# A change to a kernel

A Trainium2 kernel in raw Bass for eight cores. Each change is traced through the code before it is run; then its result is given, and at the end why.

## The inputs

From the reference program:

~~~python
kernel_name = 'mk_prb_d1_jaxref_1024_7dd415'
def setup_inputs(seed: int = 0):
    np.random.seed(seed)
    _w = jnp.asarray
    def _L0_attn_setup():
        import jax, jax.numpy as jnp
        from jax import lax
        import numpy as np
        import math
        EMBED_DIM = 1024
        NUM_HEADS = 16
        REDUCTION = 2
        key = jax.random.key(seed)
        ks = jax.random.split(key, 11)
        B, N, C = (2, 4096, EMBED_DIM)
        s = 1.0 / math.sqrt(C)
        return {'x': jax.random.normal(ks[0], (B, N, C), jnp.float32), 'q_w': jax.random.normal(ks[1], (C, C), jnp.float32) * s, 'q_b': jax.random.normal(ks[2], (C,), jnp.float32) * s, 'k_w': jax.random.normal(ks[3], (C, C), jnp.float32) * s, 'k_b': jax.random.normal(ks[4], (C,), jnp.float32) * s, 'v_w': jax.random.normal(ks[5], (C, C), jnp.float32) * s, 'v_b': jax.random.normal(ks[6], (C,), jnp.float32) * s, 'conv_w': jax.random.normal(ks[7], (C, 1, 3), jnp.float32) * 0.5, 'conv_b': jax.random.normal(ks[8], (C,), jnp.float32) * 0.1, 'out_w': jax.random.normal(ks[9], (C, C), jnp.float32) * s, 'out_b': jax.random.normal(ks[10], (C,), jnp.float32) * s}
    _L0_attn_in = _L0_attn_setup()
    def _L0_ffn_setup():
        import jax, jax.numpy as jnp
        import numpy as np
        EPS = 1e-08
        def _ternary_linear(x, w):
            alpha = jnp.mean(jnp.abs(w))
            w_t = jnp.sign(w) * (jnp.abs(w) > 0.5 * alpha).astype(w.dtype)
            w_q = w + jax.lax.stop_gradient(w_t - w)
            d = x.shape[-1]
            rms = jnp.sqrt(jnp.sum(x * x, axis=-1, keepdims=True)) / jnp.sqrt(jnp.asarray(d, x.dtype))
            x_norm = x / (rms + EPS)
            return jnp.einsum('bsd,fd->bsf', x_norm, w_q)
        key = jax.random.key(seed)
        k1, k2, k3 = jax.random.split(key, 3)
        d_model, d_ff = (1024, 4096)
        B, S = (4, 4096)
        x = jax.random.normal(k1, (B, S, d_model), dtype=jnp.float32)
        w_up = jax.random.normal(k2, (d_ff, d_model), dtype=jnp.float32) * 0.02
        w_down = jax.random.normal(k3, (d_model, d_ff), dtype=jnp.float32) * 0.02
        return {'x': x, 'w_up': w_up, 'w_down': w_down}
    _L0_ffn_in = _L0_ffn_setup()
    _d = {
        "L0_attn_x": _L0_attn_in["x"],
        "L0_attn_q_w": _L0_attn_in["q_w"],
        "L0_attn_q_b": _L0_attn_in["q_b"],
        "L0_attn_k_w": _L0_attn_in["k_w"],
        "L0_attn_k_b": _L0_attn_in["k_b"],
        "L0_attn_v_w": _L0_attn_in["v_w"],
        "L0_attn_v_b": _L0_attn_in["v_b"],
        "L0_attn_conv_w": _L0_attn_in["conv_w"],
        "L0_attn_conv_b": _L0_attn_in["conv_b"],
        "L0_attn_out_w": _L0_attn_in["out_w"],
        "L0_attn_out_b": _L0_attn_in["out_b"],
        "L0_ffn_w_up": _L0_ffn_in["w_up"],
        "L0_ffn_w_down": _L0_ffn_in["w_down"],
    }
    _x0 = _d["L0_attn_x"]
    _d["L0_attn_x"] = jax.random.normal(jax.random.fold_in(jax.random.key(seed), 1), (2, 8192, 1024), dtype=_x0.dtype)
    del _x0
    return _d
~~~

## The kernel

This version passes the check below. Parts that the changes do not touch are left out, as marked.

~~~python
import numpy as np
import ml_dtypes
from contextlib import ExitStack
import concourse.bass as bass
import concourse.mybir as mybir
from concourse.bass_utils import run_bass_kernel_spmd
F32 = mybir.dt.float32
BF16 = mybir.dt.bfloat16
FP8 = mybir.dt.float8e4
AF = mybir.ActivationFunctionType
ALU = mybir.AluOpType
AX = mybir.AxisListType
S, NQ, D, H, F = 8192, 2048, 1024, 16, 4096
CKV, QTS = 512, 512
G = D // 128
FG = F // 128
KV = S // 2
KVG = KV // 128
NCH = KV // CKV
NQT = NQ // QTS
QSUB = QTS // 128
DH = D // H
SCALE = 1.0 / float(np.sqrt(DH))
NB = 4
UR = 128 * NB
NU = S // UR
NOWN = NQ // UR
NGR = NU // 2
UW = 640
NJ = CKV // 128
WT = 1024
NPT = 4
NTERN = 64
NBLK = G * NQT
VW = 192
KVW = KV + KVG * VW
NCYC = NBLK * KVG // 2
CPB = KVG // 2
BAT = 4
NBAT = FG // BAT
def w_tile(w, width, it):
    rows, cols = w.shape
    if cols >= width:
        r, c = divmod(it, cols // width)
        return (w[r * 128:(r + 1) * 128, c * width:(c + 1) * width],
                [[width, 128], [1, width]])
    rpt = 128 * (width // cols)
    return (w[it * rpt:(it + 1) * rpt, :].rearrange("(a p) c -> p a c", p=128),
            [[width, 128], [cols, rpt // 128], [1, cols]])
def wait_all(eng, pairs):
    for s, v in pairs:
        eng.wait_ge(s, v)
POS = (3, 1, 4, 2)
SUB = (1, 3, 0, 2)
FRONT = ([("Q", 0), ("Q", 1), ("K", 0), ("V", 0), ("Q", 2), ("Q", 3)]
         + [(k, n) for n in range(1, NGR) for k in ("K", "V")])
FIRST = {kn: 8 * i for i, kn in enumerate(FRONT)}
NACC = 8 * len(FRONT)
KST = {kn: 2 * i for i, kn in enumerate([kn for kn in FRONT if kn[0] != "V"])}
NKST = 2 * len(KST)
KUSE = "".join(2 * kn[0] for kn in KST)
NFRONT, NTB = 36, 3
JOB_AT = NFRONT * [-1]
_at = 1.0
for _j in range(NFRONT, 2 * NTERN):
    if 7 <= _at % (CPB * NQT) < 13:
        _at += 13 - _at % (CPB * NQT)
    JOB_AT.append(int(_at))
    _at += 1.6 if _j < NTERN + 8 else 1.2
UP_TILE = [(t % 8) * 4 + t // 8 for t in range(32)]
WORK = [("thr", 0, 0, 1), ("thr", 0, 1, 1), ("r1", 0, 0, NB)]
for _u in range(NOWN):
    WORK += [("up", _u, fc, G) for fc in range(FG)]
    WORK += [("dn0", _u, 0, FG - 1), ("ss", _u, 0, QSUB), ("dn", _u, 0, 1)]
    for _i in range(1, 8):
        if _i == 4 and _u + 1 < NOWN:
            WORK.append(("r1", _u + 1, 0, NB))
        WORK.append(("dn", _u, _i, FG))
GROUPS = [w[:3] for w in WORK if w[0] != "dn0"]
GR = {w: r for r, w in enumerate(GROUPS)}
def lay_out(rate):
    made, end, squares = [0] * NCYC, {}, {}
    wait_sq, pos, done, credit, burst = [], 0, 0, 0.0, {}
    for c in range(NCYC):
        for _ in range(1 if c % CPB < 3 or c < JOB_AT[-1] else 2):
            if wait_sq and wait_sq[0][0] <= c:
                squares[wait_sq.pop(0)[1:]] = c
        credit = min(credit + rate, rate + 1.0)
        left = burst.get(c, 12 if c % CPB == CPB - 1 else int(credit))
        while left and pos < len(WORK):
            kind, u, i, mm = WORK[pos]
            if kind == "thr":
                ready = JOB_AT[32 * i + 31] + 1
            elif kind == "r1":
                ready = 4
            elif kind == "up" and u == 0:
                ready = JOB_AT[NTERN + 8 * (i // 8) + 7] + 1
            elif kind == "dn0" and u == 0:
                ready = JOB_AT[-1] + 1
            elif kind == "ss":
                last = (u, FG - 1)
                ready = squares[last] + 1 if last in squares else NCYC
# ... lines 103 to 109 left out
            if done == mm:
                if kind != "dn0":
                    end[kind, u, i] = c
                if kind == "up" and i % BAT == BAT - 1:
                    burst[c + 2] = 22
                    wait_sq += [(c + 3, u, f) for f in range(i - BAT + 1, i + 1)]
# ... lines 116 to 118 left out
MADE, END, SQUARES = next(x for x in (lay_out(2.0 + 0.1 * k) for k in range(100)) if x)
LAST_UP = END["up", NOWN - 1, FG - 1]
def build_nc():
    nc = bass.Bass("TRN2", target_bir_lowering=False)
    def din(name, shape):
        return nc.dram_tensor(name, shape, F32, kind="ExternalInput")
    x_rot = din("x_rot", [S, D])
    x_halo = din("x_halo", [NOWN, D])
    qwT_in = din("qwT", [D, D]); q_b = din("q_b", [128, G])
    kwT_in = din("kwT", [D, D]); k_b = din("k_b", [128, G])
    vwT_in = din("vwT", [D, D]); v_b = din("v_b", [128, G])
    owT_in = din("owT", [D, D]); out_b = din("out_b", [1, D])
    conv_w = din("conv_w", [128, 3 * G]); conv_b = din("conv_b", [128, G])
    wupT_in = din("wupT", [D, F])
    wdnT_in = din("wdnT", [F, D])
    y = nc.dram_tensor("y", [NQ, D], F32, kind="ExternalOutput")
    ident_in = nc.dram_tensor("ident", [128, 128], BF16, kind="ExternalInput")
    xo_sc = nc.dram_tensor("xo_sc", [D, NQ], BF16)
    q_sc = nc.dram_tensor("q_sc", [D, NQ], BF16)
    kt_sc = nc.dram_tensor("kt_sc", [D, KV], BF16)
    vp_sc = nc.dram_tensor("vp_sc", [D, KVG * VW], BF16)
    at_sc = nc.dram_tensor("at_sc", [D, NQ], BF16)
    yp_sc = nc.dram_tensor("yp_sc", [NQ, D], F32)
    es = ExitStack()
    def sb(name, shape, dt, scope=es):
        return scope.enter_context(nc.sbuf_tensor(name, shape, dt))
    def sem(name):
        return es.enter_context(nc.semaphore(name))
    def sems(name, n):
        return [sem(f"{name}{i}") for i in range(n)]
    qb_sb = sb("qb_sb", [128, G], F32)
    kb_sb = sb("kb_sb", [128, G], F32)
    vb_sb = sb("vb_sb", [128, G], F32)
# ... lines 152 to 165 left out
    qwT = sb("qwT_sb", [128, G * D], BF16, scope_f)
    kwT = sb("kwT_sb", [128, G * D], BF16, scope_f)
    vwT = sb("vwT_sb", [128, G * D], BF16, scope_f)
    xnT = [sb(f"xnT{i}", [128, G * 2 * UW], BF16, scope_f) for i in range(2)]
    xdT = [sb(f"xdT{i}", [128, G * CKV], BF16, scope_f) for i in range(2)]
# ... lines 171 to 186 left out
    PTW = [sb(f"ptw{i}", [128, 1024], BF16) for i in range(NPT)]
# ... lines 188 to 210 left out
    pW3 = es.enter_context(nc.psum_tensor("pw3", [128, 1024], F32))
    pG, pH = pW3[:, 0:512], pW3[:, 512:1024]
    scope_t = ExitStack()
    pT = [scope_t.enter_context(nc.psum_tensor(f"pt{i}", [128, 1024], BF16))
          for i in range(2)]
    scope_t.close()
    pW = [es.enter_context(nc.psum_tensor(f"pw{i}", [128, 1024], F32))
# ... lines 218 to 222 left out
    pO = ps[0:4]
    d_w, d_small, d_x = sems("d_w", 4), sem("d_small"), sems("d_x", 3)
    d_x0, d_halo = sems("d_x0", NB), sem("d_halo")
    v_const, d_obc = sem("v_const"), sem("d_obc")
# ... lines 227 to 247 left out
    SMALL = 6 * 16
    def n_slot(n, slot, of=2):
        return (n - slot + of - 1) // of
    def stored(k):
        return ((d_qst if KUSE[k] == "Q" else d_kst)[k % 3], 16 * KUSE[k % 3:k + 1:3].count(KUSE[k]))
    front_end = ([(a_norm, NU * NB), (p_tp, NU * NB), (v_ev, NU * NB), (g_s3, NU), (a_tap, G * NGR),
                  (v_conv, G * NGR), (p_acc, NACC), (a_acc, NACC),
                  (d_xo[0], 32), (d_xo[1], 32)]
                 + [stored(k) for k in range(NKST - 3, NKST)]
                 + [(d_vst[i], 16 * n_slot(2 * NGR, i, 3)) for i in range(3)])
    def kept(blk):
        return CPB * (blk + 1) > LAST_UP
    STORED = [blk for blk in range(NBLK) if not kept(blk)]
    ATTN_IN = 16 * len({blk // NQT for blk in STORED})
    def dn_read(k):
        u, j = divmod(k, QSUB)
        return max(END["dn", u, 2 * j + 1], END["ss", u, 0] + 2)
    def job_tile(j):
        wi, it = divmod(j % NTERN, 32)
        return wi, UP_TILE[it] if j >= NTERN and wi == 0 else it
    w_pair = (wupT_in, wdnT_in)
    def sub_rows(t, u, a):
        return t[u * UR:(u + 1) * UR, :].rearrange("(p a) c -> p a c", a=NB)[:, a, :]
    def sp_program(e):
        for a in range(NB):
            e.dma_start(out=xbuf[0][:, a * D:(a + 1) * D], in_=sub_rows(x_rot, 0, a)).then_inc(d_x0[a], 16)
        e.dma_start(out=ident_sb[:, :], in_=ident_in[:, :]).then_inc(d_small, 16)
        e.dma_start(out=xh, in_=x_halo[:, :]).then_inc(d_halo, 16)
        for vec, t in ((conv_w, cw_sb), (conv_b, cb_sb), (q_b, qb_sb), (k_b, kb_sb), (v_b, vb_sb)):
            e.dma_start(out=t[:, :], in_=vec[:, :]).then_inc(d_small, 16)
        e.dma_start(out=xbuf[1][:, :],
                    in_=x_rot[UR:2 * UR, :].rearrange("(p a) c -> p (a c)", a=NB)).then_inc(d_x[1], 16)
        def own_rows(u):
            n, ul = divmod(u, 2)
            e.wait_ge(v_ev, NB * (u + 1))
            e.dma_start(out=xo_sc[0:D, u * UR:(u + 1) * UR].rearrange("(g p) c -> p g c", p=128),
                        in_=bass.AP(xnT[n % 2], ul * UW + 128, [[G * 2 * UW, 128], [2 * UW, G], [1, UR]])
                        ).then_inc(d_xo[n % 2], 16)
        for u in range(2, NU):
            if u == 2:
                e.wait_ge(a_hn, 1)
            else:
                e.wait_ge(a_norm, NB * (u - 2))
            e.dma_start(out=xbuf[u % 3][:, :],
                        in_=x_rot[u * UR:(u + 1) * UR, :].rearrange("(p a) c -> p (a c)", a=NB)
                        ).then_inc(d_x[u % 3], 16)
            if u in (3, 4):
                own_rows(u - 3)
            elif u == 6:
                own_rows(2)
                own_rows(3)
        def front_tile(j):
            b = j % 5
            if j >= 5:
                e.wait_ge(v_abs, j - 4)
            elif b < 3:
                e.wait_ge(a_norm, NB * 14)
            else:
                e.wait_ge(a_norm, NB * 15)
            src_w, ap = w_tile(wupT_in, WT, j) if j < 32 else w_tile(wdnT_in, WT, j - 32)
            e.dma_start(out=bass.AP(xbuf[1 if b < 3 else 2], (1, 2, 3, 0, 1)[b] * WT, [[NB * D, 128]] + ap[1:]),
                        in_=src_w).then_inc(d_fl[b], 16)
        for j in range(10):
            front_tile(j)
        e.wait_ge(p_tp, NU * NB)
# ... lines 313 to 315 left out
        for n in range(NGR):
            if n == 5:
                for j in range(10, 18):
                    front_tile(j)
            elif n == 6:
                for j in range(18, 26):
                    front_tile(j)
            elif n == 7:
                for j in range(26, NFRONT):
                    front_tile(j)
            e.wait_ge(*stored(KST["K", n]))
            e.dma_start(out=ktg[0][:, n * CKV:(n + 1) * CKV],
                        in_=kt_sc[0:128, n * CKV:(n + 1) * CKV]).then_inc(d_kv0[n], 16)
            for k in (2 * n, 2 * n + 1):
                e.wait_ge(d_vst[k % 3], 16 * (k // 3 + 1))
# ... lines 331 to 333 left out
        def pair(g):
            if g == 1:
                e.wait_ge(v_abs, NFRONT)
            else:
                e.wait_ge(p_av, (g - 1) * NQT * KVG)
            for src, t in ((kt_sc, ktg), (q_sc, qg), (vp_sc, vg)):
                e.dma_start(out=t[g % 2][:, :], in_=src[g * 128:(g + 1) * 128, :]).then_inc(d_kv[g % 2], 16)
        def weight_tile(j):
            k = j - NFRONT
            if k >= NTB:
                if j < NTERN + NTB:
                    e.wait_ge(v_abs, j - NTB + 1)
                else:
                    e.wait_ge(v_tern, j - NTB - NTERN + 1)
            wi, it = job_tile(j)
            src_w, ap = w_tile(w_pair[wi], WT, it)
            e.dma_start(out=bass.AP(twb[k % NTB], 0, ap), in_=src_w).then_inc(d_tl[k % NTB], 16)
        def unit_rows(u):
            if u >= 1:
                e.wait_ge(p_f, GR["up", u - 1, FG - 1] + 1)
            e.dma_start(out=bass.AP(xf, 0, [[G * QTS, 128], [QTS, G], [1, QTS]]),
                        in_=xo_sc[0:D, u * QTS:(u + 1) * QTS].rearrange("(g p) c -> p g c", p=128)
                        ).then_inc(d_xf, 16)
        def rows_of_x(k):
            u, j = divmod(k, QSUB)
            if k < 2:
                e.wait_ge(v_tern, NTERN)
            else:
                e.wait_ge(d_yp[k % 2], 16 * (k // 2))
            e.dma_start(out=xo[k % 2][:, :], in_=sub_rows(x_rot, u, SUB[j])).then_inc(d_xo2[k % 2], 16)
        unit_rows(0)
        e.dma_start(out=obc[:, :], in_=bass.AP(out_b, 0, [[0, 128], [1, D]])).then_inc(d_obc, 16)
        for c in range(NCYC):
            for j in range(NFRONT, 2 * NTERN):
                if JOB_AT[j] - 5 == c or (c == 0 and JOB_AT[j] < 5):
                    weight_tile(j)
            if c % (CPB * NQT) == 2 and c // (CPB * NQT) + 1 < G:
                pair(c // (CPB * NQT) + 1)
            for u in range(1, NOWN):
# ... lines 373 to 377 left out
            for k in range(2, NOWN * QSUB):
                if c == dn_read(k - 2) + 3:
                    rows_of_x(k)
            if c == LAST_UP + 2:
                e.wait_ge(p_f, GR["up", NOWN - 1, FG - 1] + 1)
                for i in range(2):
                    e.wait_ge(d_at[i], 16 * n_slot(len(STORED), i))
                for g in range(G):
                    w = QTS * sum(blk // NQT == g for blk in STORED)
                    if w:
                        e.dma_start(out=attnT[:, g * NQ:g * NQ + w],
                                    in_=at_sc[g * 128:(g + 1) * 128, 0:w]).then_inc(d_attn, 16)
        e.wait_ge(p_f, len(GROUPS))
        for k in range(NOWN * QSUB):
            e.wait_ge(d_yp[k % 2], 16 * (k // 2 + 1))
            if k >= 8:
                e.wait_ge(d_y[k % 8], 16)
            e.dma_start(out=yo[k % 8][:, :], in_=yp_sc[k * 128:(k + 1) * 128, :]).then_inc(d_yo[k % 8], 16)
        for i in range(8):
            e.wait_ge(d_y[i], 32)
    def pool_program(e):
        e.wait_ge(d_x0[NB - 1], 16)
        for h in range(2):
            e.dma_start(out=bass.AP(qwT, h * 512, [[G * D, 128], [D, G], [1, 512]]),
                        in_=qwT_in[:, h * 512:(h + 1) * 512].rearrange("(g p) c -> p g c", p=128)
                        ).then_inc(d_w[h], 16)
        e.wait_ge(d_x[1], 16)
        for i, (src, t) in enumerate(((kwT_in, kwT), (vwT_in, vwT))):
            e.dma_start(out=bass.AP(t, 0, [[G * D, 128], [D, G], [1, D]]),
                        in_=src[:, :].rearrange("(g p) c -> p g c", p=128)).then_inc(d_w[2 + i], 16)
        def shifted(u):
            n, ul = divmod(u, 2)
            e.wait_ge(v_ev, NB * (u + 1))
            e.tensor_copy(bass.AP(xnT[n % 2], ul * UW + 1, [[G * 2 * UW, 128], [2 * UW, G], [1, 127]]),
                          bass.AP(xnT[n % 2], ul * UW + 256, [[G * 2 * UW, 128], [2 * UW, G], [1, 127]]))
            if u % 4 == 0:
                e.wait_ge(v_halo, 1)
                last = bass.AP(halo_t, u // 4, [[G * NOWN, 128], [NOWN, G], [1, 1]])
            else:
                pn, pul = divmod(u - 1, 2)
                last = bass.AP(xnT[pn % 2], pul * UW + 256 + 127, [[G * 2 * UW, 128], [2 * UW, G], [1, 1]])
            e.tensor_copy(bass.AP(xnT[n % 2], ul * UW, [[G * 2 * UW, 128], [2 * UW, G], [1, 1]]),
                          last).then_inc(g_s3, 1)
        def store_fm(kn, dst, col, halves=range(2)):
            for h in halves:
                k = KST[kn] + h
                e.wait_ge(a_acc, FIRST[kn] + 4 * h + 4)
                e.dma_start(out=dst[h * 512:(h + 1) * 512, col:col + 512].rearrange("(g p) c -> p g c", p=128),
                            in_=kst[k % 3][:, :]).then_inc(d_kst[k % 3], 16)
        def store_rows(n):
            for h in range(2):
                k = 2 * n + h
                e.wait_ge(a_acc, FIRST["V", n] + 4 * h + 4)
                e.dma_start(out=bass.AP(vp_sc, (n * NJ + 2 * h) * VW,
                                        [[KVG * VW, 128], [128 * KVG * VW, G], [1, 2 * VW]]),
                            in_=vst[k % 3][:, :]).then_inc(d_vst[k % 3], 16)
        for u in range(4):
            shifted(u)
        store_fm(("K", 0), kt_sc, 0)
        shifted(4)
        shifted(5)
        store_rows(0)
        for n in range(1, NGR):
            for h in range(2):
                if 2 * n + 4 < NU:
                    shifted(2 * n + 4 + h)
                store_fm(("K", n), kt_sc, n * CKV, [h])
            store_rows(n)
        def plus_bias(k):
            e.wait_ge(d_xo2[k % 2], 16 * (k // 2 + 1))
            if k == 0:
                e.wait_ge(d_obc, 16)
            e.tensor_tensor(xo[k % 2][:, :], xo[k % 2][:, :], obc[:, :], ALU.add).then_inc(g_xo, 1)
        for c in range(NCYC + CPB):
            blk = c // CPB - 1
            if c % CPB == 4 and blk in STORED:
                g, qt = divmod(blk, NQT)
                e.wait_ge(v_att, blk + 1)
                e.dma_start(out=at_sc[g * 128:(g + 1) * 128, qt * QTS:(qt + 1) * QTS],
                            in_=atb[blk % 2][:, :]).then_inc(d_at[blk % 2], 16)
            if c == CPB * NQT * (G - 1) + 4:
                e.wait_ge(p_av, (G - 1) * NQT * KVG)
                e.dma_start(out=bass.AP(kvw, 0, [[2 * KVW, 128], [D, G], [1, D]]),
                            in_=owT_in[:, :].rearrange("(g p) c -> p g c", p=128)).then_inc(d_ow, 16)
            if c == JOB_AT[-1] + 3:
                plus_bias(0)
                plus_bias(1)
            for k in range(NOWN * QSUB):
                u, j = divmod(k, QSUB)
                if c == dn_read(k) + 2:
                    e.wait_ge(v_f, GR["dn", u, 2 * j + 1] + 1)
                    e.dma_start(out=yp_sc[k * 128:(k + 1) * 128, :], in_=xo[k % 2][:, :]).then_inc(d_yp[k % 2], 16)
                if k >= 2 and c == dn_read(k - 2) + 4:
                    plus_bias(k)
    def act_program(s):
        s.wait_ge(v_const, 1)
        def rstd(u):
            b = u % 3
            s.wait_ge(v_aggr, NB * (u + 1))
            s.activation(lnt[b][:, 0:NB], mv[b][:, 1:2 * NB:2], AF.Ln,
                         bias=epsln[:, 0:1], scale=1.0).then_inc(a_ln, 1)
            s.wait_ge(a_ln, u + 1)
            s.activation(lnt[b][:, NB:2 * NB], lnt[b][:, 0:NB], AF.Exp,
                         bias=0.0, scale=-0.5).then_inc(a_rs, 1)
            if u < NOWN:
                if u >= 1:
                    s.wait_ge(v_r1, 3 * u)
                s.activation(rmt[:, 0:NB], mv[b][:, 1:2 * NB:2], AF.Ln,
                             bias=tiny[:, 0:1], scale=1.0).then_inc(a_rms, 1)
                s.wait_ge(a_rms, 2 * u + 1)
                s.activation(rmt[:, NB:2 * NB], rmt[:, 0:NB], AF.Exp, bias=0.0, scale=0.5).then_inc(a_rms, 1)
        def norm_rows(u, a):
            if a == 0:
                s.wait_ge(v_nmr, u + 1)
                if u == 1:
                    s.wait_ge(p_ht, 1)
                if u >= 2:
                    s.wait_ge(p_tp, NB * (u - 1))
            s.activation(nbuf[u % 2][:, a * D:(a + 1) * D], xbuf[u % 3][:, a * D:(a + 1) * D],
                         AF.Identity, bias=lnt[u % 3][:, 2 * NB + a:2 * NB + a + 1],
                         scale=lnt[u % 3][:, NB + a:NB + a + 1]).then_inc(a_norm, 1)
        def left_tap(n, g):
            i = n * G + g
            if g == 0:
                s.wait_ge(g_s3, 2 * n + 2)
            if i >= 3:
                s.wait_ge(v_conv, i - 2)
            s.activation(cacc[i % 3][:, :],
                         bass.AP(xnT[n % 2], g * 2 * UW, [[G * 2 * UW, 128], [UW, 2], [1, 256]]),
                         AF.Identity, bias=cb_sb[:, g:g + 1], scale=cw_sb[:, g * 3:g * 3 + 1]).then_inc(a_tap, 1)
        def out_fm(kn, og, bias):
            r, k = FIRST[kn] + og, KST[kn] + og // 4
            s.wait_ge(p_acc, r + 1)
            if og % 4 == 0 and k >= 3:
                s.wait_ge(*stored(k - 3))
            s.activation(kst[k % 3][:, (og % 4) * 512:(og % 4) * 512 + 512], acc[r % 6][:, 0:512],
                         AF.Identity, bias=bias[:, og:og + 1], scale=1.0).then_inc(a_acc, 1)
        def store_queries(u, h):
            k = KST["Q", u] + h
            s.wait_ge(a_acc, FIRST["Q", u] + 4 * h + 4)
            s.dma_start(out=q_sc[h * 512:(h + 1) * 512, u * UR:(u + 1) * UR].rearrange("(g p) c -> p g c", p=128),
                        in_=kst[k % 3][:, :]).then_inc(d_qst[k % 3], 16)
        def out_rows(n, i):
            r, k = FIRST["V", n] + i, 2 * n + i // 4
            s.wait_ge(p_acc, r + 1)
            if i % 4 == 0 and k >= 3:
                s.wait_ge(d_vst[k % 3], 16 * (k // 3))
            jg, half = divmod(i, 2)
            s.activation(bass.AP(vst[k % 3], half * 8 * VW + (jg % 2) * VW,
                                 [[G * 2 * VW, 128], [2 * VW, 4], [128, 2], [1, 64]]),
                         acc[r % 6][:, 0:512].rearrange("p (g h c) -> p g h c", g=4, h=2),
                         AF.Identity, bias=0.0, scale=1.0).then_inc(a_acc, 1)
        rstd(0)
        for a in range(NB):
            norm_rows(0, a)
        s.wait_ge(v_hag, 1)
        s.activation(lnt[2][0:NOWN, 0:1], mv[2][0:NOWN, 1:2], AF.Ln,
                     bias=epsln[0:NOWN, 0:1], scale=1.0).then_inc(a_hln, 1)
        s.wait_ge(a_hln, 1)
        s.activation(lnt[2][0:NOWN, 1:2], lnt[2][0:NOWN, 0:1], AF.Exp, bias=0.0, scale=-0.5).then_inc(a_hrs, 1)
        s.wait_ge(v_hnm, 1)
        s.activation(nbuf[1][0:NOWN, 0:D], xh, AF.Identity,
                     bias=lnt[2][0:NOWN, 2:3], scale=lnt[2][0:NOWN, 1:2]).then_inc(a_hn, 1)
        rstd(1)
        for a in range(NB):
            norm_rows(1, a)
        s.wait_ge(d_small, SMALL)
        rstd(2)
        for i in range(G):
            out_fm(("Q", 0), i, qb_sb)
            if i < 4:
                norm_rows(2, i)
            else:
                left_tap(0, i - 4)
            if i % 4 == 3:
                store_queries(0, i // 4)
        rstd(3)
        for i in range(G):
            out_fm(("Q", 1), i, qb_sb)
            if i < 4:
                left_tap(0, 4 + i)
            else:
                norm_rows(3, i - 4)
            if i % 4 == 3:
                store_queries(1, i // 4)
        rstd(4)
        for i in range(G):
            out_fm(("K", 0), i, kb_sb)
            left_tap(1, i)
            if i % 2 == 0:
                norm_rows(4, i // 2)
        rstd(5)
        for i in range(G):
            out_rows(0, i)
            if i < 4:
                norm_rows(5, i)
        rstd(6)
        for u in (2, 3):
            for i in range(G):
                out_fm(("Q", u), i, qb_sb)
                if i < 4:
                    norm_rows(4 + u, i)
                if i % 4 == 3:
                    store_queries(u, i // 4)
            rstd(5 + u)
        for n in range(1, NGR):
            for i in range(G):
                out_fm(("K", n), i, kb_sb)
                if n + 1 < NGR:
                    left_tap(n + 1, i)
                if i >= 4 and 2 * n + 6 < NU:
                    norm_rows(2 * n + 6, i - 4)
            if 2 * n + 7 < NU:
                rstd(2 * n + 7)
            for i in range(G):
                out_rows(n, i)
                if i < 4 and 2 * n + 7 < NU:
                    norm_rows(2 * n + 7, i)
            if 2 * n + 8 < NU:
                rstd(2 * n + 8)
        def exps(n):
            s.wait_ge(p_qk, n + 1)
            if n >= NPT:
                s.wait_ge(p_av, n - NPT + 1)
            s.activation(PTW[n % NPT][:, :], pW[n % 2][:, :], AF.Exp, bias=0.0, scale=SCALE).then_inc(a_e, 1)
        def gelus(u, b):
            k = u * NBAT + b
            s.wait_ge(v_f, GR["up", u, b * BAT + BAT - 1] + 1)
            s.activation(hT[:, b * BAT * QTS:(b + 1) * BAT * QTS], stage[k % 2][:, :], AF.Gelu).then_inc(a_g, 1)
        def rms_of_hidden(u):
            s.wait_ge(v_f, GR["ss", u, 0] + 1)
            s.activation(r2t[:, QSUB:2 * QSUB], r2t[:, 0:QSUB], AF.Ln, bias=0.0, scale=1.0 / F).then_inc(a_l2, 1)
            s.wait_ge(a_l2, u + 1)
            s.activation(r2t[:, 2 * QSUB:3 * QSUB], r2t[:, QSUB:2 * QSUB], AF.Exp,
                         bias=0.0, scale=0.5).then_inc(a_e2, 1)
# ... lines 613 to 628 left out
    def dve_program(v):
        for t in vst:
            v.memset(bass.AP(t, 64, [[G * 2 * VW, 128], [VW, 2 * G], [1, 64]]), 1.0)
        v.memset(ones_bsq[:, :], 1.0)
        v.memset(ones_sq[:, :], 1.0)
        v.memset(tiny[:, :], 1e-30)
        v.memset(epsln[:, :], 1e-5).then_inc(v_const, 1)
        def stats(u, a):
            b = u % 3
            if a == 0:
                if u == 0:
                    v.wait_ge(v_const, 1)
                else:
                    v.wait_ge(d_x[b], 16 * (u // 3 + (1 if b else 0)))
                if u >= 3:
                    v.wait_ge(a_norm, NB * (u - 2))
                if u == 1:
                    v.wait_ge(v_hag, 1)
                if u == 2:
                    v.wait_ge(a_hn, 1)
            if u == 0:
                v.wait_ge(d_x0[a], 16)
            if NB * u + a >= 1:
                v.wait_ge(v_aggr, NB * u + a)
            v.bn_stats(stat[:, 0:6], xbuf[b][:, a * D:a * D + 512])
            v.bn_stats(stat[:, 6:12], xbuf[b][:, a * D + 512:a * D + 1024]).then_inc(v_stat, 1)
            v.wait_ge(v_stat, NB * u + a + 1)
            v.bn_aggr(mv[b][:, a * 2:a * 2 + 2], stat[:, :]).then_inc(v_aggr, 1)
        def shift(u):
            b = u % 3
            v.wait_ge(v_aggr, NB * (u + 1))
            v.wait_ge(a_rs, u + 1)
            v.scalar_tensor_tensor(lnt[b][:, 2 * NB:3 * NB], mv[b][:, 0:2 * NB:2], -1.0,
                                   lnt[b][:, NB:2 * NB], ALU.mult, ALU.mult).then_inc(v_nmr, 1)
            if u < NOWN:
                v.wait_ge(a_rms, 2 * u + 2)
                v.tensor_mul(rmt[:, 2 * NB:3 * NB], rmt[:, NB:2 * NB], lnt[b][:, NB:2 * NB]).then_inc(v_r1, 1)
                v.wait_ge(v_r1, 3 * u + 1)
                v.tensor_scalar(rmt[:, 3 * NB:4 * NB], rmt[:, 2 * NB:3 * NB], 1e-8, None,
                                ALU.add).then_inc(v_r1, 1)
                v.wait_ge(v_r1, 3 * u + 2)
                c = u * NB
                v.reciprocal(r1c[:, c:c + 2], rmt[:, 3 * NB + 1:4 * NB:2])
                v.reciprocal(r1c[:, c + 2:c + 4], rmt[:, 3 * NB:4 * NB:2]).then_inc(v_r1, 1)
        def evacuate(u, rows=range(NB)):
            n, ul = divmod(u, 2)
            for a in rows:
                v.wait_ge(p_tp, NB * u + a + 1)
                if a == 0 and ul == 0 and n >= 2:
                    v.wait_ge(v_conv, G * (n - 1))
                    v.wait_ge(g_s3, 2 * n - 1)
                    if n < 4:
                        v.wait_ge(p_acc, FIRST["Q", 2 * n - 3] + 8)
                        v.wait_ge(d_xo[n % 2], 32)
                v.tensor_copy(bass.AP(xnT[n % 2], ul * UW + POS[a] * 128, [[G * 2 * UW, 128], [2 * UW, G], [1, 128]]),
                              pT[(NB * u + a) % 2][:, 0:G * 128]).then_inc(v_ev, 1)
        def conv(n, g):
            i = n * G + g
            c = cacc[i % 3]
            def cols(off):
                return bass.AP(xnT[n % 2], g * 2 * UW + off, [[G * 2 * UW, 128], [UW, 2], [1, 256]])
            v.wait_ge(a_tap, i + 1)
            if i == 0:
                v.wait_ge(d_small, SMALL)
            v.scalar_tensor_tensor(c[:, :], cols(384), cw_sb[:, g * 3 + 1:g * 3 + 2], c[:, :],
                                   ALU.mult, ALU.add).then_inc(v_mid, 1)
            v.wait_ge(v_mid, i + 1)
            if g == 0 and n >= 2:
                v.wait_ge(p_acc, FIRST["V", n - 2] + 8)
            v.scalar_tensor_tensor(xdT[n % 2][:, g * CKV:(g + 1) * CKV], cols(128),
                                   cw_sb[:, g * 3 + 2:g * 3 + 3], c[:, :],
                                   ALU.mult, ALU.add).then_inc(v_conv, 1)
# ... lines 701 to 711 left out
                wi = j // 32
                v.wait_ge(v_abs, j + 1)
                v.reduce_sum(asum[:, NTERN + wi:NTERN + wi + 1], asum[:, 32 * wi:32 * (wi + 1)],
                             axis=AX.X).then_inc(v_asum, 1)
        for a in range(NB):
            stats(0, a)
        shift(0)
        v.wait_ge(d_halo, 16)
        v.wait_ge(v_aggr, NB)
        v.bn_stats(stat[0:NOWN, 0:6], xh[:, 0:512])
        v.bn_stats(stat[0:NOWN, 6:12], xh[:, 512:1024]).then_inc(v_hst, 1)
        v.wait_ge(v_hst, 1)
        v.bn_aggr(mv[2][0:NOWN, 0:2], stat[0:NOWN, :]).then_inc(v_hag, 1)
        v.wait_ge(a_hrs, 1)
        v.scalar_tensor_tensor(lnt[2][0:NOWN, 2:3], mv[2][0:NOWN, 0:1], -1.0, lnt[2][0:NOWN, 1:2],
                               ALU.mult, ALU.mult).then_inc(v_hnm, 1)
        evacuate(0)
        v.wait_ge(p_ht, 1)
        v.tensor_copy(halo_t[:, :], pT[0][:, 0:G * NOWN]).then_inc(v_halo, 1)
        for a in range(NB):
            stats(1, a)
        shift(1)
        evacuate(1)
        for a in range(NB):
            stats(2, a)
        shift(2)
        for g in range(G):
            conv(0, g)
            if g < 4:
                stats(3, g)
            if g == 4:
                shift(3)
        for a in range(NB):
            stats(4, a)
        shift(4)
        evacuate(2)
        evacuate(3)
        for g in range(G):
            conv(1, g)
            if g < 4:
                stats(5, g)
            if g == 4:
                shift(5)
        evacuate(4)
        for a in range(NB):
            stats(6, a)
        evacuate(5)
        shift(6)
        for u in (7, 8, 9):
            for a in range(NB):
                stats(u, a)
            if u < 9:
                shift(u)
        for n in range(1, NGR - 1):
            for g in range(G):
                if 2 * n + 4 < NU:
                    evacuate(2 * n + 4 + g // NB, [g % NB])
                conv(n + 1, g)
            if 2 * n + 7 < NU:
                shift(2 * n + 7)
            for u in (2 * n + 8, 2 * n + 9):
                if u < NU:
                    for a in range(NB):
                        stats(u, a)
            if 2 * n + 8 < NU:
                shift(2 * n + 8)
            if n >= 4:
                for j in range(*((0, 4), (4, 9), (9, NFRONT))[n - 4]):
                    abs_sum(j)
        wait_all(v, front_end)
        def ternary(j):
            k, jj = j - NFRONT, j - NTERN
            tile = twb[k % NTB]
            wi, it = job_tile(j)
            if wi == 0:
                c = (it // 4) * F + (it % 4) * WT
                dst = wup8[:, c:c + WT]
            else:
                dst = wdn8[:, it * WT:(it + 1) * WT]
            v.wait_ge(d_tl[k % NTB], 16 * (k // NTB + 1))
            if jj == 0:
                v.wait_ge(v_thr, 2)
# ... lines 794 to 799 left out
        def norm_copies(blk):
            v.wait_ge(p_av, (blk + 1) * KVG)
            if blk >= 1:
                v.wait_ge(v_num, blk)
                v.wait_ge(v_att, blk)
            v.tensor_copy(denb[0:64, :], pAV[0][64:128, 0:QTS])
            v.tensor_copy(rawb[0:64, :], pAV[0][0:64, 0:QTS]).then_inc(v_lo, 1)
            v.tensor_copy(denb[64:128, :], pAV[1][0:64, 0:QTS])
            v.tensor_copy(rawb[64:128, :], pAV[1][64:128, 0:QTS]).then_inc(v_hi, 1)
        def norm_half(blk, h):
            v.wait_ge(v_lo, blk + 1)
            v.wait_ge(v_hi, blk + 1)
            v.reciprocal(denb[:, h * 256:h * 256 + 256], denb[:, h * 256:h * 256 + 256]).then_inc(v_rcp, 1)
# ... lines 813 to 826 left out
        def diagonals(u):
            if u >= 1:
                v.wait_ge(p_f, GR["r1", u - 1, 0] + 1)
            for j in range(NB):
                ins = v.tensor_scalar(dg[:, j * 128:(j + 1) * 128], ident_sb[:, :],
                                      r1c[:, u * NB + j:u * NB + j + 1], None, ALU.mult)
            ins.then_inc(v_dg, 1)
        def scale_rows(u, gs):
            v.wait_ge(d_xf, 16 * (u + 1))
            v.wait_ge(v_f, GR["r1", u, 0] + 1)
            for g in gs:
                v.tensor_mul(xf[:, g * QTS:(g + 1) * QTS], xf[:, g * QTS:(g + 1) * QTS],
                             bcf[:, :]).then_inc(v_xf, 1)
# ... lines 840 to 853 left out
        def read_group(kind, u, i):
# ... lines 855 to 857 left out
            if kind == "thr":
                v.tensor_scalar(thr_t[i][:, :], bank[:, 0:1], 0.5 / (F * D), None, ALU.mult).then_inc(v_f, 1)
                v.wait_ge(v_f, r + 1)
                v.tensor_scalar(nthr_t[i][:, :], thr_t[i][:, :], -1.0, None, ALU.mult).then_inc(v_thr, 1)
            elif kind == "r1":
                if u >= 1:
                    v.wait_ge(v_xf, G * u)
                v.tensor_copy(bcf[:, :], bank[:, 0:QTS]).then_inc(v_f, 1)
            elif kind == "up":
                k = u * NBAT + i // BAT
                if k >= 2:
                    v.wait_ge(a_g, k - 1)
                v.tensor_copy(stage[k % 2][:, (i % BAT) * QTS:(i % BAT + 1) * QTS],
                              bank[:, 0:QTS]).then_inc(v_f, 1)
            elif kind == "ss":
                if u >= 1:
                    v.wait_ge(a_l2, u)
# ... lines 875 to 890 left out
        for c in range(NCYC):
            blk = c // CPB - 1
            if c % CPB < 2 and blk >= 0:
                norm_half(blk, c % CPB)
            elif c % CPB == 2 and blk >= 0:
                norm_out(blk)
            for j in range(2 * NTERN):
# ... lines 898 to 925 left out
    def pe_program(t):
        def halo_rows():
            t.wait_ge(a_hn, 1)
            t.wait_ge(v_ev, NB - 1)
            for g in range(G):
                ins = t.transpose(pT[0][:, g * NOWN:(g + 1) * NOWN], nbuf[1][0:NOWN, g * 128:(g + 1) * 128],
                                  ident_sb[0:NOWN, 0:NOWN])
            ins.then_inc(p_ht, 1)
        t.wait_ge(d_small, SMALL)
        def turn(u, rows=range(NB)):
            for a in rows:
                k = NB * u + a
                t.wait_ge(a_norm, k + 1)
                if k == NB:
                    t.wait_ge(v_halo, 1)
                if k >= 2:
                    t.wait_ge(v_ev, k - 1)
                for g in range(G):
                    ins = t.transpose(pT[k % 2][:, g * 128:(g + 1) * 128],
                                      nbuf[u % 2][:, a * D + g * 128:a * D + (g + 1) * 128], ident_sb[:, :])
                ins.then_inc(p_tp, 1)
        def free_acc(r):
            if r >= 6:
                t.wait_ge(a_acc, r - 5)
        def queries(u, cols=range(G)):
            n, ul = divmod(u, 2)
            t.wait_ge(v_ev, NB * (u + 1))
            for og in cols:
                if u == 0 and og % 4 == 0:
                    t.wait_ge(d_w[og // 4], 16)
                r = FIRST["Q", u] + og
                free_acc(r)
                for ic in range(G):
                    c = ic * 2 * UW + ul * UW + 128
                    ins = t.matmul(acc[r % 6][:, 0:512], qwT[:, ic * D + og * 128:ic * D + og * 128 + 128],
                                   xnT[n % 2][:, c:c + 512], start=(ic == 0), stop=(ic == G - 1))
                ins.then_inc(p_acc, 1)
        def keys(n):
            t.wait_ge(d_w[2], 16)
            for og in range(G):
                r = FIRST["K", n] + og
                free_acc(r)
                for ic in range(G):
                    if og == 0:
                        t.wait_ge(v_conv, n * G + ic + 1)
                    ins = t.matmul(acc[r % 6][:, 0:512], kwT[:, ic * D + og * 128:ic * D + og * 128 + 128],
                                   xdT[n % 2][:, ic * CKV:(ic + 1) * CKV], start=(ic == 0), stop=(ic == G - 1))
                ins.then_inc(p_acc, 1)
                if n >= 1 and 2 * n + 4 < NU:
                    turn(2 * n + 4 + og // NB, [og % NB])
        def value_rows(n):
            t.wait_ge(d_w[3], 16)
            for i in range(G):
                jg, half = divmod(i, 2)
                r = FIRST["V", n] + i
                free_acc(r)
                for ic in range(G):
                    c = ic * CKV + jg * 128
                    ins = t.matmul(acc[r % 6][:, 0:512], xdT[n % 2][:, c:c + 128],
                                   vwT[:, ic * D + half * 512:ic * D + half * 512 + 512],
                                   start=(ic == 0), stop=(ic == G - 1))
                ins.then_inc(p_acc, 1)
                if n == 0:
                    turn(4 + i // NB, [i % NB])
        for n in range(NGR):
            if n == 0:
                turn(0)
                halo_rows()
                queries(0, range(4))
                turn(1)
                queries(0, range(4, G))
                queries(1)
                turn(2)
                turn(3)
            if n == 1:
                queries(2)
                queries(3)
            keys(n)
            value_rows(n)
        def scores(n):
            blk, kc = divmod(n, KVG)
            g, qt = divmod(blk, NQT)
            col = qt * QTS
            k_tile, q_tile = ktg[g % 2], qg[g % 2]
            if kc == 0 and qt == 0:
                if g >= 1:
                    t.wait_ge(d_kv[g % 2], 48 * ((g + 1) // 2))
                else:
                    t.wait_ge(d_q0, 16)
            if blk == 0 and kc % NJ == 0:
                t.wait_ge(d_kv0[kc // NJ], 32)
            if n >= 2:
                t.wait_ge(a_e, n - 1)
            elif n == 0:
                t.wait_ge(v_ev, NU * NB)
            else:
                t.wait_ge(a_acc, NACC)
            t.matmul(pW[n % 2][:, 0:QTS], k_tile[0:64, kc * 128:(kc + 1) * 128],
                     q_tile[0:64, col:col + QTS], start=True, stop=True)
            t.matmul(pW[n % 2][:, 512:512 + QTS], k_tile[64:128, kc * 128:(kc + 1) * 128],
                     q_tile[64:128, col:col + QTS], start=True, stop=True).then_inc(p_qk, 1)
        def values(n, heads=range(2)):
            blk, kc = divmod(n, KVG)
            t.wait_ge(a_e, n + 1)
            c = kc * VW
            for hd in heads:
                if kc == 0 and blk >= 1:
                    t.wait_ge((v_lo, v_hi)[hd], blk)
                ins = t.matmul(pAV[hd][:, 0:QTS], vg[(blk // NQT) % 2][:, c + hd * 64:c + hd * 64 + 128],
                               PTW[n % NPT][:, hd * 512:hd * 512 + QTS], start=(kc == 0), stop=(kc == KVG - 1))
            if hd == 1:
                ins.then_inc(p_av, 1)
        def feed_forward():
            def bank(kind, u, i):
                r = GR[kind, u, i]
                if r >= 2:
                    t.wait_ge(v_f, r - 1)
                return pF[r % 2]
# ... lines 1044 to 1048 left out
            def spread_r1(u):
                t.wait_ge(v_dg, u + 1)
                b = bank("r1", u, 0)
                for j in range(NB):
                    ins = t.matmul(b[:, j * 128:(j + 1) * 128], ones_bsq[:, :], dg[:, j * 128:(j + 1) * 128],
                                   start=True, stop=True)
                    if j == NB - 1:
                        ins.then_inc(p_f, 1)
                    yield
            yield from spread_r1(0)
            for u in range(NOWN):
# ... lines 1060 to 1073 left out
                for i in range(8):
                    j, half = divmod(i, 2)
                    if i == 4 and u + 1 < NOWN:
                        yield from spread_r1(u + 1)
                    b = bank("dn", u, i)
                    for fc in range(FG):
                        if i == 0 and fc % BAT == 0:
                            t.wait_ge(a_g, u * NBAT + fc // BAT + 1)
                        if i == 0 and fc == FG - 1:
                            t.wait_ge(v_acc, FG * (u + 1))
                            bs = bank("ss", u, 0)
# ... lines 1085 to 1147 left out
def kernel(**inputs):
    x = np.ascontiguousarray(np.asarray(inputs["L0_attn_x"], dtype=np.float32))
    B = x.shape[0]
# ... lines 1151 to 1155 left out
    common = dict(
        qwT=flip("L0_attn_q_w"), q_b=by_row("L0_attn_q_b"),
        kwT=flip("L0_attn_k_w"), k_b=by_row("L0_attn_k_b"),
        vwT=flip("L0_attn_v_w"), v_b=by_row("L0_attn_v_b"),
        owT=flip("L0_attn_out_w"), out_b=f32c(inputs["L0_attn_out_b"]).reshape(1, D),
        conv_w=np.ascontiguousarray(
# ... lines 1162 to 1187 left out
~~~

## The check

Each version is built for the chip and then run in the instruction-level simulator with its race detector on. The run must end, and the outputs must be finite and agree with the reference within bounds. A version can fail by a data race, a semaphore race, a deadlock, NaN or inf, wrong values, a read of memory that it has not written, or a refusal by the build. The simulator fills memory that was never written with NaN and refuses most reads of bytes that still belong to an earlier tile. The race detector takes semaphore waits and drains, with what follows from them, as order. Queue order serves between TensorE's matmuls and transposes, except in the row-tile case below; on another engine it does not order a compute instruction's write after an earlier compute instruction's read, whatever the distance. It also counts as data races, when nothing orders them, two engines on one PSUM bank and 32-partition quadrant, reads included; two matmuls from different row tiles of one tiling mode into one bank and quadrant; and two Pool instructions in which different Q7 cores both read or both write the same 16 partitions, the cores being counted from each operand's start partition. A wait on an engine's compute instruction covers its earlier compute instructions. Most reads of SBUF or PSUM bytes last written under another tensor's name are refused, padding included.

## Change 1, to the kernel above

~~~diff
--- before.py
+++ after.py
@@ -52,7 +52,7 @@
         eng.wait_ge(s, v)
 POS = (3, 1, 4, 2)
 SUB = (1, 3, 0, 2)
-FRONT = ([("Q", 0), ("Q", 1), ("K", 0), ("V", 0), ("Q", 2), ("Q", 3)]
+FRONT = ([("Q", 0), ("Q", 1), ("K", 0), ("Q", 2), ("Q", 3), ("V", 0)]
          + [(k, n) for n in range(1, NGR) for k in ("K", "V")])
 FIRST = {kn: 8 * i for i, kn in enumerate(FRONT)}
 NACC = 8 * len(FRONT)
@@ -275,6 +275,7 @@
         e.dma_start(out=xh, in_=x_halo[:, :]).then_inc(d_halo, 16)
         for vec, t in ((conv_w, cw_sb), (conv_b, cb_sb), (q_b, qb_sb), (k_b, kb_sb), (v_b, vb_sb)):
             e.dma_start(out=t[:, :], in_=vec[:, :]).then_inc(d_small, 16)
+        e.wait_ge(d_w[0], 16)
         e.dma_start(out=xbuf[1][:, :],
                     in_=x_rot[UR:2 * UR, :].rearrange("(p a) c -> p (a c)", a=NB)).then_inc(d_x[1], 16)
         def own_rows(u):
@@ -286,6 +287,7 @@
         for u in range(2, NU):
             if u == 2:
                 e.wait_ge(a_hn, 1)
+                e.wait_ge(d_w[2], 16)
             else:
                 e.wait_ge(a_norm, NB * (u - 2))
             e.dma_start(out=xbuf[u % 3][:, :],
@@ -398,13 +400,13 @@
     def pool_program(e):
         e.wait_ge(d_x0[NB - 1], 16)
         for h in range(2):
+            if h == 1:
+                e.wait_ge(d_x[1], 16)
             e.dma_start(out=bass.AP(qwT, h * 512, [[G * D, 128], [D, G], [1, 512]]),
                         in_=qwT_in[:, h * 512:(h + 1) * 512].rearrange("(g p) c -> p g c", p=128)
                         ).then_inc(d_w[h], 16)
-        e.wait_ge(d_x[1], 16)
-        for i, (src, t) in enumerate(((kwT_in, kwT), (vwT_in, vwT))):
-            e.dma_start(out=bass.AP(t, 0, [[G * D, 128], [D, G], [1, D]]),
-                        in_=src[:, :].rearrange("(g p) c -> p g c", p=128)).then_inc(d_w[2 + i], 16)
+        e.dma_start(out=bass.AP(kwT, 0, [[G * D, 128], [D, G], [1, D]]),
+                    in_=kwT_in[:, :].rearrange("(g p) c -> p g c", p=128)).then_inc(d_w[2], 16)
         def shifted(u):
             n, ul = divmod(u, 2)
             e.wait_ge(v_ev, NB * (u + 1))
@@ -431,9 +433,15 @@
                 e.dma_start(out=bass.AP(vp_sc, (n * NJ + 2 * h) * VW,
                                         [[KVG * VW, 128], [128 * KVG * VW, G], [1, 2 * VW]]),
                             in_=vst[k % 3][:, :]).then_inc(d_vst[k % 3], 16)
-        for u in range(4):
-            shifted(u)
-        store_fm(("K", 0), kt_sc, 0)
+        shifted(0)
+        shifted(1)
+        e.wait_ge(d_x[0], 16)
+        e.dma_start(out=bass.AP(vwT, 0, [[G * D, 128], [D, G], [1, D]]),
+                    in_=vwT_in[:, :].rearrange("(g p) c -> p g c", p=128)).then_inc(d_w[3], 16)
+        store_fm(("K", 0), kt_sc, 0, [0])
+        shifted(2)
+        store_fm(("K", 0), kt_sc, 0, [1])
+        shifted(3)
         shifted(4)
         shifted(5)
         store_rows(0)
@@ -538,53 +546,64 @@
         s.wait_ge(v_hnm, 1)
         s.activation(nbuf[1][0:NOWN, 0:D], xh, AF.Identity,
                      bias=lnt[2][0:NOWN, 2:3], scale=lnt[2][0:NOWN, 1:2]).then_inc(a_hn, 1)
+        s.wait_ge(d_small, SMALL)
+        for i in range(4):
+            out_fm(("Q", 0), i, qb_sb)
+        store_queries(0, 0)
         rstd(1)
         for a in range(NB):
             norm_rows(1, a)
-        s.wait_ge(d_small, SMALL)
-        rstd(2)
+        for i in range(4, G):
+            out_fm(("Q", 0), i, qb_sb)
+        store_queries(0, 1)
         for i in range(G):
-            out_fm(("Q", 0), i, qb_sb)
             if i < 4:
-                norm_rows(2, i)
-            else:
-                left_tap(0, i - 4)
-            if i % 4 == 3:
-                store_queries(0, i // 4)
-        rstd(3)
-        for i in range(G):
+                left_tap(0, 2 * i)
+                left_tap(0, 2 * i + 1)
             out_fm(("Q", 1), i, qb_sb)
-            if i < 4:
-                left_tap(0, 4 + i)
-            else:
-                norm_rows(3, i - 4)
             if i % 4 == 3:
                 store_queries(1, i // 4)
-        rstd(4)
         for i in range(G):
             out_fm(("K", 0), i, kb_sb)
+            if i == 1:
+                rstd(2)
+            if 2 <= i < 6:
+                norm_rows(2, i - 2)
+        rstd(3)
+        for a in range(NB):
+            norm_rows(3, a)
+        for i in range(G):
+            out_fm(("Q", 2), i, qb_sb)
             left_tap(1, i)
-            if i % 2 == 0:
-                norm_rows(4, i // 2)
+            if i % 4 == 3:
+                store_queries(2, i // 4)
+        for i in range(G):
+            out_fm(("Q", 3), i, qb_sb)
+            if i == 2:
+                rstd(4)
+            if 3 <= i < 7:
+                norm_rows(4, i - 3)
+            if i % 4 == 3:
+                store_queries(3, i // 4)
         rstd(5)
         for i in range(G):
             out_rows(0, i)
             if i < 4:
                 norm_rows(5, i)
-        rstd(6)
-        for u in (2, 3):
-            for i in range(G):
-                out_fm(("Q", u), i, qb_sb)
-                if i < 4:
-                    norm_rows(4 + u, i)
-                if i % 4 == 3:
-                    store_queries(u, i // 4)
-            rstd(5 + u)
+            elif i == 4:
+                rstd(6)
+            if i >= 4:
+                norm_rows(6, i - 4)
+        rstd(7)
         for n in range(1, NGR):
             for i in range(G):
                 out_fm(("K", n), i, kb_sb)
                 if n + 1 < NGR:
                     left_tap(n + 1, i)
+                if n == 1 and i < 4:
+                    norm_rows(7, i)
+                if n == 1 and i == 4:
+                    rstd(8)
                 if i >= 4 and 2 * n + 6 < NU:
                     norm_rows(2 * n + 6, i - 4)
             if 2 * n + 7 < NU:
@@ -732,36 +751,33 @@
             stats(1, a)
         shift(1)
         evacuate(1)
-        for a in range(NB):
-            stats(2, a)
-        shift(2)
         for g in range(G):
             conv(0, g)
-            if g < 4:
-                stats(3, g)
-            if g == 4:
-                shift(3)
-        for a in range(NB):
-            stats(4, a)
-        shift(4)
+        for u in (2, 3):
+            for a in range(NB):
+                stats(u, a)
+            shift(u)
         evacuate(2)
         evacuate(3)
         for g in range(G):
             conv(1, g)
-            if g < 4:
-                stats(5, g)
-            if g == 4:
-                shift(5)
+            if g >= 4:
+                stats(4, g - 4)
+        shift(4)
+        for a in range(NB):
+            stats(5, a)
+        shift(5)
         evacuate(4)
         for a in range(NB):
             stats(6, a)
+        shift(6)
         evacuate(5)
-        shift(6)
-        for u in (7, 8, 9):
+        for u in (7, 8):
             for a in range(NB):
                 stats(u, a)
-            if u < 9:
-                shift(u)
+            shift(u)
+        for a in range(NB):
+            stats(9, a)
         for n in range(1, NGR - 1):
             for g in range(G):
                 if 2 * n + 4 < NU:
@@ -995,12 +1011,12 @@
                 turn(1)
                 queries(0, range(4, G))
                 queries(1)
+            keys(n)
+            if n == 0:
                 turn(2)
                 turn(3)
-            if n == 1:
                 queries(2)
                 queries(3)
-            keys(n)
             value_rows(n)
         def scores(n):
             blk, kc = divmod(n, KVG)
~~~

### Trace

1. Hunks in the diff's order.
 - `FRONT`: V0 goes after Q3, so `FIRST` becomes Q0 0, Q1 8, K0 16, Q2 24, Q3 32, V0 40, K1 48.
 - SP: a wait on `d_w[0]` before the unit 1 load, and one on `d_w[2]` before the unit 2 load.
 - Pool: the second half of `qwT` waits for `d_x[1]`; the `vwT` load moves after `shifted(1)` and a wait on `d_x[0]`; the K0 stores are interleaved with `shifted(2)` and `shifted(3)`.
 - ACT: new order of `rstd`, `norm_rows`, `left_tap` and `out_fm`; `norm_rows(7)` and `rstd(8)` go into the K1 loop.
 - DVE: `stats`/`shift` move after the convs; `shift(6)` precedes `evacuate(5)`; `shift(8)` still precedes the loop over n.
 - PE: `keys(0)` runs before `turn(2)`, `turn(3)`, `queries(2)`, `queries(3)`.

2. Accumulator numbering. PE issues Q0, Q1, K0, Q2, Q3, V0, K1; ACT drains Q0 in two halves, then Q1, K0, Q2, Q3, `out_rows(0)`, K1. Both follow the new `FRONT`, so `p_acc` and `a_acc` count matching groups. `KST` skips V, so its values stay Q0 0, Q1 2, K0 4, Q2 6, Q3 8, K1 10. `NACC` is unchanged.

3. Loads. Does SP's wait on `d_w[0]` close a cycle with Pool's wait on `d_x[1]`? Pool issues half 0 after `d_x0[NB - 1]` alone, so `d_w[0]` arrives, then unit 1's load, then half 1 and `kwT`. Unit 2 waits for `d_w[2]`, which needs only `d_x[1]`. Pool's later `e.wait_ge(d_x[0], 16)` is met by unit 3, whose load waits for `a_norm` 4. Unit 6, the next on `d_x[0]`, waits for `a_norm` 16, which comes after DVE's own wait for unit 3's data. No second increment can meet that wait in place of the first.

4. Units 0 and 1. ACT drains Q0 groups 0 to 3 before `rstd(1)`; PE computes those from unit 0 and `d_w[0]` without unit 1. DVE's `shift(1)` then gets `a_rs` 2, and `evacuate(1)` follows `turn(1)`. `left_tap(0, 0)` needs `g_s3` 2, which Pool reaches before its `d_x[0]` wait. The taps need `v_conv` up to 5 while DVE runs exactly `conv(0, g)`. This part advances.

5. K0, then units 2 and 3. `keys(0)` needs `v_conv` 1 to 8, all available. `rstd(2)` at i == 1 needs `v_aggr` 12, from `stats(2)` right after the convs. `shift(3)` needs `a_rs` 4, from `rstd(3)` after the K0 loop; that loop depends only on `keys(0)`. `norm_rows(3)` needs `p_tp` 8. PE's `turn(2)` waits for `v_ev` 9 at k = 10; `evacuate(2)` comes after `shift(3)`, which ACT has by then released.

6. Staging for Q2 and Q3. `out_fm` at k = 7 waits on `stored(4)`, which is `d_kst[1]` at 16; Pool stores K0 half 0 after `a_acc` 20. At k = 8 it waits on `stored(5)`, `d_kst[2]` at 16, after `a_acc` 24. Pool's `shifted(2)` between the two needs `v_ev` 12, which does not need Q2 drained. `left_tap(1, 0)` needs `g_s3` 4, supplied by `shifted(3)`.

7. Unit 4 and reuse of `mv[1]`, `lnt[1]`. `stats(4, 0)` waits for `d_x[1]` 32 and `a_norm` 8, so ACT's reads for unit 1 are ordered before the rewrite. `rstd(4)` waits for `v_aggr` 20, which carries that order back to ACT's own write of `lnt[1]`. `rstd(4)` at i == 2 of Q3 gives `shift(4)` its `a_rs` 5.

8. V0 with units 5 and 6. DVE: `shift(5)` gets `a_rs` 6 from `rstd(5)` before `out_rows(0, 0)`. `evacuate(4)` needs `v_conv` 8, `g_s3` 3, `p_acc` 16 and `d_xo[0]` 32, all reached. `rstd(6)` at i == 4 needs `v_aggr` 28; `stats(6)` follows `evacuate(4)`, which needs `p_tp` 20, given after PE's value row 3. `shift(6)` then gets `a_rs` 7, and `evacuate(5)` frees PE's `turn(5, [2])`, which wants `v_ev` 21. V0 completes.

9. Units 7 and 8. After `evacuate(5)` DVE runs `stats(7)`, `shift(7)`, `stats(8)`, `shift(8)`, `stats(9)`, then the loop whose first trip is `evacuate(6, [0])` and `conv(2, 0)`. `shift(7)` needs `a_rs` 8, from `rstd(7)` just before ACT's K1 loop. `shift(8)` runs `v.wait_ge(a_rs, u + 1)`, that is 9. The ninth `rstd` in ACT's order is `rstd(8)`, now at `if n == 1 and i == 4:`.

10. Can ACT reach i == 4 of K1 while DVE stands in `shift(8)`? Each trip calls `left_tap(n + 1, i)`, that is `left_tap(2, i)`, whose index is 2 * 8 + i and whose wait is `s.wait_ge(v_conv, i - 2)` on that index.
 - Trip 0: index 16, `v_conv` 14.
 - Trip 1: index 17, `v_conv` 15.
 - Trip 2: index 18, `v_conv` 16.
 - Trip 3: index 19, `v_conv` 17.
 `conv(0)` and `conv(1)` give 16 increments in all. Trips 0 to 2 pass, with `norm_rows(7, 0..2)`, which needs `v_nmr` 8 and `p_tp` 24.

11. Trip 3 needs the seventeenth `v_conv`, the one from `conv(2, 0)`. That call follows `shift(8)` on DVE. `shift(8)` waits for `a_rs` 9 from `rstd(8)`, which follows trip 3's tap on ACT. ACT waits for DVE and DVE for ACT. Even trip 4 puts `left_tap(2, 4)`, wanting `v_conv` 18, before `rstd(8)`.

12. Is there another source for either count? `v_conv` is incremented only in `conv` and `a_rs` only in `rstd` in the printed lines; the halo uses `a_hrs`. The removed ACT code called `rstd(5 + u)` with u = 3, so unit 8's `rstd` preceded the K1 loop. The move is what ties the knot. The rest of the front end cannot proceed.

13. Remaining places. `evacuate(6)` would want `v_conv` 16, `g_s3` 5, `p_acc` 40 and `d_xo[1]` 32, which raises no fault but lies behind the block. `conv(2, 0)` would want `p_acc` 48, V0 finished, consistent with the new `FIRST`. Partly left out are parts of `sp_program`, `abs_sum`, `lay_out` and the attention helpers; none is needed for this cycle.

14. Weighing. Steps 3 to 8 order the moved accesses by explicit waits and show no race. The cycle of steps 9 to 11 depends on no timing: ACT at `left_tap(2, 3)` and DVE at `shift(8)` wait for each other on every schedule. The forecast is that the run stops there in a deadlock.

Verdict before the run: it deadlocks (chance of passing: 3 in 100).

### Result

The version deadlocked.

~~~text
DeadlockException: Deadlock detected!
simulate(): machine quiescent with 5 timeline(s) still parked — deadlock:
  Core 0: PE waits for DVE, DVE waits for ACT, ACT waits for PE.
  Core 0: PE is stuck at I-8634 (EventSemaphore, just before kernel.py:960): v_ev (Sem132) is 24 and must be >= 25. DVE I-1202 (TensorCopy, kernel.py:702) would add 1, but comes 29 instructions after I-1173, where DVE is stuck; 39 more instructions would add to it.
  Core 0: DVE is stuck at I-1173 (EventSemaphore, just before kernel.py:680): a_rs (Sem126) is 8 and must be >= 9. ACT I-4295 (Activation, kernel.py:488) would add 1, but comes 13 instructions after I-4282, where ACT is stuck; 7 more instructions would add to it.
  Core 0: ACT is stuck at I-4282 (EventSemaphore, just before kernel.py:521): p_acc (Sem139) is 51 and must be >= 52. PE I-8651 (Matmult, kernel.py:987) would add 1, but comes 17 instructions after I-8634, where PE is stuck; 108 more instructions would add to it.
  Core 0: SP is stuck at I-84 (EventSemaphore, just before kernel.py:293): a_norm (Sem130) is 31 and must be >= 32. ACT I-4286 (Activation, kernel.py:504) would add 1, but comes 4 instructions after I-4282, where ACT is stuck; 32 more instructions would add to it.
  Core 0: PL is stuck at I-575 (EventSemaphore, just before kernel.py:413): v_ev (Sem132) is 24 and must be >= 28. DVE I-1202 (TensorCopy, kernel.py:702) would add 1, but comes 29 instructions after I-1173, where DVE is stuck; 39 more instructions would add to it.
~~~

## Trying a fix

Steps 9 to 11 found the knot: DVE waits in `shift(8)` for `a_rs` 9 (8 held) from `rstd(8)`. The run stops ACT one call earlier than step 11, at `out_fm` of trip 3 (`p_acc` 51 of 52), because PE's `turn(6, [2])` wants `v_ev` 25. `rstd(8)` must come before trip 3.

~~~diff
--- before.py
+++ after.py
@@ -603,5 +603,5 @@
                 if n == 1 and i < 4:
                     norm_rows(7, i)
-                if n == 1 and i == 4:
+                if n == 1 and i == 0:
                     rstd(8)
                 if i >= 4 and 2 * n + 6 < NU:
~~~

Trip 0 needs only `p_acc` 49 and `v_conv` 14. `rstd(8)` then needs `v_aggr` 36; `stats(8)` follows `shift(7)`, and unit 8's load needs `a_norm` 24, so neither needs a later K1 trip. Unit 5's uses of `lnt[2]` are over. DVE can then reach `evacuate(6, [0])` and `conv(2, 0)`. The risk is a fault behind the old stop, but from `rstd(9)` on the order matches the passing version. Chance of passing: 88 in 100.

The patched version passed the check.

The run confirms that the first fault is gone and that no other lay behind it in the simulator; the patched version was not run on a chip. The patch cures the knot and keeps the change, with `rstd(8)` still in the K1 loop. ACT now waits for `v_aggr` 36 in trip 0, ahead of trips 1 to 4. No other printed `rstd` needs the same move.

The forecast's "Trip 0 needs only `p_acc` 49 and `v_conv` 14" is false: it also needs `stored(7)`, `g_s3` 6, `v_nmr` 8 and `p_tp` 24.

## Why change 1 failed

The deciding rule comes from the code and the message: each engine runs its program in order, and a wait can never pass when only instructions behind blocked ones can supply its count. Before the change `rstd(5 + u)` with u = 3 ran ahead of the K1 loop and protected `shift(8)`. A chip would hang as well, since the counts depend on no timing (not run on a chip).

The trace in hindsight. The forecast of a deadlock was right. Steps 9 and 12 decided it, with the finding of step 11 that `rstd(8)` sits behind work that DVE has yet to release.

Step 14 is false: "ACT at `left_tap(2, 3)` and DVE at `shift(8)` wait for each other". ACT stops earlier in trip 3, at `out_fm`, and PE is the third member of the cycle. The tap's wait for `v_conv` 17 is a real second block behind it; the patched version removes it too. Step 11's "ACT waits for DVE and DVE for ACT" leaves out PE in the same way.

Step 5 is false: "that loop depends only on `keys(0)`". The K0 loop also needs `v_aggr` 12, `v_r1` 6, `v_nmr` 3, `p_tp` 4 and `stored(1)`, `stored(2)`.

The failing run got past the orders of steps 3 to 8 without a report, and the patched version passed with them unchanged.

To carry over. When a producer call is moved later on one engine, check whether any call that now precedes it, including its waits through a third engine, needs work that the consumer's engine issues only after its wait for that producer.
